# A change to a kernel

A Trainium2 kernel in Tile. Each change is traced through the code before it is run; then its result is given, and at the end why.

## The inputs

From the reference program:

~~~python
kernel_name = 'mk_cond_resid_d2_seqx_r4_e79b26'
~~~

The reference program's inputs, by name, type and shape:

~~~text
x: float32 [2, 1024, 256]
cond_1024: float32 [2, 256]
L0_cond_W_in: float32 [256, 256]
L0_cond_b_in: float32 [256]
L0_cond_Wih0: float32 [768, 256]
L0_cond_Whh0: float32 [768, 256]
L0_cond_bih0: float32 [768]
L0_cond_bhh0: float32 [768]
L0_cond_Wih1: float32 [768, 256]
L0_cond_Whh1: float32 [768, 256]
L0_cond_bih1: float32 [768]
L0_cond_bhh1: float32 [768]
L0_cond_W_out: float32 [256, 256]
L0_cond_b_out: float32 [256]
L0_cond_W_gate: float32 [256, 256]
L0_cond_b_gate: float32 [256]
L1_cond_router_W: float32 [512, 8]
L1_cond_router_bias: float32 [8]
L1_cond_w1: float32 [256, 512]
L1_cond_w3: float32 [256, 512]
L1_cond_w2: float32 [512, 256]
L1_cond_W1e: float32 [8, 256, 256]
L1_cond_W2e: float32 [8, 256, 256]
~~~

## The kernel

This version passes the check below. Parts that the changes do not touch are left out, as marked.

~~~python
from contextlib import ExitStack
import concourse.bass as bass
import concourse.tile as tile
from concourse import mybir
from concourse.masks import make_identity
from concourse._compat import with_exitstack
FP = mybir.dt.float32
BF = mybir.dt.bfloat16
I32 = mybir.dt.int32
F16 = mybir.dt.float16
AF = mybir.ActivationFunctionType
ALU = mybir.AluOpType
AX = mybir.AxisListType
PSUM = bass.MemoryType.PSUM
P = 128
B = 2
T = 1024
D = 256
KD = D // P
N = B * T
HS = 512
KS = HS // P
E = 8
Q = 4
U = D // Q
WIDE = 6 * U + 8
R = P // Q
J = R // B
S = T // J
AHEAD = (64, 44)
TOL = 2.0**-18
TB = 512
MB = 256
NT = N // P
BIG = 3.0e38
NB = 2 * NT + E - 1
IDS = 8
NW = -(-NB // IDS)
EARLY = 2
B_IN, B_OUT, B_GATE, COND, RBIAS = 0, 2, 4, 6, 10
PACKED = 18
@with_exitstack
def gru_moe(ctx, tc, xT, vec, bias, w_in, wih0, whh0, wih1, whh1, w_out, w_gate, router, w1, w3, w2, w1e, w2e, out):
    nc = tc.nc
    const = ctx.enter_context(tc.tile_pool(name="const", bufs=1))
    def weights(src, k, m, name, pool=const):
        t = pool.tile([P, k, m], FP, name=name)
        nc.sync.dma_start(out=t, in_=src.rearrange("(k p) m -> p k m", p=P))
        return t
    def by_sum(ps):
        return ps[:, 0 : 6 * U].rearrange("p (u c) -> p c u", c=6)
    def cols(i):
        return slice(R * i, R * (i + 1))
    vec_sb = const.tile([P, PACKED], FP, name="vec_sb")
    nc.scalar.dma_start(out=vec_sb, in_=vec)
    w_in_sb = weights(w_in, KD, D, "w_in_sb")
    x_sb = const.tile([P, KD, N], FP, name="x_sb")
    xT_v = xT.rearrange("(k p) n -> p k n", p=P)
    def load_x(n0):
        for k in range(KD):
            nc.sync.dma_start(out=x_sb[:, k, n0 : n0 + TB], in_=xT_v[:, k, n0 : n0 + TB])
    load_x(0)
    hs1 = const.tile([P, KD, N], FP, name="h1")
    count = const.tile([P, 1], I32, name="count")
    ones = const.tile([P, 1], FP, name="ones")
    nc.vector.memset(ones, 1.0)
    warm = const.tile([P, 1], FP, name="warm")
    nc.scalar.activation(warm, ones, AF.Sigmoid)
    mix_bias = const.tile([P, KD, B], FP, name="mix_bias")
    for k in range(KD):
        nc.vector.tensor_scalar(
            mix_bias[:, k, :],
            vec_sb[:, COND + k * B : COND + (k + 1) * B],
            vec_sb[:, B_IN + k : B_IN + k + 1],
            None,
            ALU.add,
        )
    class Steps:
        def __init__(self, stack, tag, on_pe, less_z):
            def pool(name, **kw):
                return stack.enter_context(tc.tile_pool(name=name + tag, **kw))
            self.gru_only = gru_only = pool("gru_only", bufs=1)
            self.edge = edge = pool("edge", bufs=1)
            self.step_pool = pool("step", bufs=3)
            self.p_step, self.p_mix = pool("p_step", bufs=1, space=PSUM), pool("p_mix", bufs=2, space=PSUM)
            self.sums, self.rows, self.states, self.starts, self.start_rows = ({} for _ in range(5))
            both = []
            for layer in range(2):
                t = edge.tile([P, 2, 3, U], FP, name=f"both{layer}")
                for q in range(Q):
                    nc.scalar.dma_start(
                        out=t[cols(q)].rearrange("p i g u -> p (i g u)"),
                        in_=bias[layer, q : q + 1, :].to_broadcast([R, 2 * 3 * U]),
                    )
                both.append(t)
            wih0_sb = weights(wih0, KD, 3 * D, "wih0_sb", gru_only)
            whh0_sb = weights(whh0, KD, 3 * D, "whh0_sb", gru_only)
            wih1_sb = weights(wih1, KD, 3 * D, "wih1_sb", gru_only)
            whh1_sb = weights(whh1, KD, 3 * D, "whh1_sb", gru_only)
            self.wih, self.whh = (wih0_sb, wih1_sb), (whh0_sb, whh1_sb)
            if less_z:
                for t, i, engine in (
                    (wih0_sb, 1, nc.vector),
# ... lines 104 to 106 left out
                ):
                    part = t.rearrange("p k (q g u) -> p (k q) g u", q=Q, g=3)[:, :, i, :]
                    engine.tensor_scalar(part, part, -1.0, None, ALU.mult)
            self.picks = gru_only.tile([P, Q, R], BF, name="picks")
            nc.gpsimd.memset(self.picks, 0.0)
            for q in range(Q):
                nc.gpsimd.memset(self.picks[32 * q : 32 * q + 3, q, :], 1.0)
            upto = gru_only.tile([P, 3], FP, name="upto")
# ... lines 115 to 118 left out
            only = gru_only.tile([P, 3], FP, name="only")
            nc.vector.tensor_copy(only, upto)
            nc.vector.tensor_tensor(only[:, 1:3], upto[:, 1:3], upto[:, 0:2], ALU.subtract)
            self.parts, self.sum_bias = {}, []
            for layer in range(2):
                bt = gru_only.tile([P, 4, U], FP, name=f"bt{layer}")
                self.sum_bias.append(bt)
                nc.vector.tensor_copy(bt[:, 0, :], both[layer][:, 1, 2, :])
                nc.vector.tensor_tensor(bt[:, 1:3, :], both[layer][:, 0, 0:2, :], both[layer][:, 1, 0:2, :], ALU.add)
                nc.vector.tensor_copy(bt[:, 3, :], both[layer][:, 0, 2, :])
                if less_z:
                    nc.vector.tensor_scalar(bt[:, 2, :], bt[:, 2, :], -1.0, None, ALU.mult)
                if layer not in on_pe:
                    continue
                part = gru_only.tile([P, 4, U], BF, name=f"part{layer}")
                for i in range(3):
                    rounded = edge.tile([P, 4, U], BF, name=f"rounded{layer}{i}")
                    nc.vector.tensor_copy(rounded, bt)
                    if i < 2:
                        rest = edge.tile([P, 4, U], FP, name=f"rest{layer}{i}")
                        nc.vector.tensor_tensor(rest, bt, rounded, ALU.subtract)
                        bt = rest
                    if i == 0:
                        nc.vector.tensor_scalar(part, rounded, only[:, 0:1], None, ALU.mult)
                    else:
                        nc.vector.scalar_tensor_tensor(part, rounded, only[:, i : i + 1], part, ALU.mult, ALU.add)
                self.parts[layer] = part
            self.mixed_pool = pool("mixed", bufs=2)
        def mix(self, n0):
            mixed = self.mixed_pool.tile([P, KD, MB], FP, name="mixed")
            def piece(m):
                ps = self.p_mix.tile([P, MB], FP, name="ps_mix")
                def products():
                    for k in range(KD):
                        ins = nc.tensor.matmul(
                            out=ps,
                            lhsT=w_in_sb[:, k, m * P : (m + 1) * P],
                            rhs=x_sb[:, k, n0 : n0 + MB],
                            start=(k == 0),
                            stop=(k == KD - 1),
                        )
                        if k == 0:
                            tc.keep_in_program_order(ins)
                def rest():
                    of = ps.rearrange("p (s b j) -> p s b j", b=B, j=J)
                    to = mixed[:, m, :].rearrange("p (s b j) -> p s b j", b=B, j=J)
                    for b in range(B):
                        tc.keep_in_program_order(
                            nc.scalar.activation(
                                to[:, :, b, :], of[:, :, b, :], AF.Tanh, bias=mix_bias[:, m, b : b + 1]
                            )
                        )
                return products, rest
            return mixed, [piece(m) for m in range(KD)]
        def times_input(self, layer, out, given, start):
            for k in range(KD):
                for q in range(Q):
                    ins = nc.tensor.matmul(
                        out=out[cols(q), :, :],
                        lhsT=given(k),
                        rhs=self.wih[layer][:, k, q * 3 * U : (q + 1) * 3 * U].rearrange("p (g u) -> p g u", g=3),
                        start=start and k == 0,
                        stop=start and k == KD - 1,
                        tile_position=(0, 32 * q),
                    )
                    if start and k == 0 and q == 0:
                        tc.keep_in_program_order(ins)
        def begin(self, layer, given):
            ps = self.sums[layer] = self.p_step.tile([P, WIDE], FP, name=f"ps_step{layer}", bufs=2)
            for q in range(Q):
                nc.tensor.matmul(
                    out=by_sum(ps)[cols(q), 0:4, :],
                    lhsT=self.picks[:, q, :],
                    rhs=self.parts[layer],
                    start=True,
                    stop=False,
                    tile_position=(0, 32 * q),
                )
            self.times_input(layer, by_sum(ps)[:, 1:4, :], given, False)
        def add_state(self, layer, given_by_act=False):
            for k in range(KD):
                for q in range(Q):
                    nc.tensor.matmul(
                        out=by_sum(self.sums[layer])[cols(q), 0:3, :],
                        lhsT=self.states[layer][:, k, :],
                        rhs=self.whh[layer][:, k, q * 3 * U : (q + 1) * 3 * U].rearrange("p (g u) -> p g u", g=3),
                        start=False,
                        stop=(k == KD - 1),
                        tile_position=(0, 32 * q),
                        skip_group_check=given_by_act,
                    )
        def finish(self, layer, to):
            ps, h = self.sums[layer], self.rows[layer]
            def new(name, width=U):
                return self.step_pool.tile([P, width], FP, name=f"{name}{layer}")
            a, s, n, zh, zn, row = (new(name) for name in ("a", "s", "n", "zh", "zn", "row"))
            sums = by_sum(ps)
            r, z = new("r"), new("z")
            nc.scalar.activation(r, sums[:, 1, :], AF.Sigmoid)
            nc.scalar.activation(z, sums[:, 2, :], AF.Sigmoid)
            nc.vector.tensor_tensor(a, sums[:, 0, :], r, ALU.mult)
            nc.vector.tensor_tensor(s, a, sums[:, 3, :], ALU.add)
            nc.scalar.activation(n, s, AF.Tanh)
            nc.vector.tensor_tensor(zh, z, h, ALU.mult)
            nc.vector.scalar_tensor_tensor(zn, z, 1.0, n, ALU.subtract, ALU.mult)
            nc.vector.tensor_tensor(row, zh, zn, ALU.subtract)
            nc.vector.transpose(to, row)
            self.rows[layer], self.states[layer] = row, to
        def finish_scanned(self, layer, to, tick):
            ps, h = self.sums[layer], self.rows[layer]
            sums = by_sum(ps)
            gates = self.gates[layer][tick % 2]
            nc.scalar.activation(gates[:, :, :, 1], sums[:, 1:3, :], AF.Sigmoid)
            s = ps[:, 4 : 4 + 6 * U : 3]
            nc.vector.tensor_tensor_scan(
                s,
                gates[:, 0, :, :].rearrange("p u i -> p (u i)"),
                ps[:, 0 : 6 * U : 3],
                0.0,
                ALU.mult,
                ALU.add,
            )
            n = self.n_pool.tile([P, U, 2], FP, name=f"n{layer}")
            nc.scalar.activation(n[:, :, 0], s[:, 1 : 2 * U : 2], AF.Tanh, scale=-1.0)
            tc.keep_in_program_order(
                nc.vector.scalar_tensor_tensor(n[:, :, 1], gates[:, 1, :, 1], 1.0, h, ALU.subtract, ALU.mult)
            )
            row = self.step_pool.tile([P, U, 2], FP, name=f"row{layer}")
            nc.vector.tensor_tensor_scan(
                row.rearrange("p u i -> p (u i)"),
                gates[:, 1, :, :].rearrange("p u i -> p (u i)"),
                n.rearrange("p u i -> p (u i)"),
                0.0,
                ALU.mult,
                ALU.subtract,
            )
            nc.vector.transpose(to, row[:, :, 1])
            self.rows[layer], self.states[layer] = row[:, :, 1], to
    later = {}
    def load_later():
        for name, src, k, m in (
            ("w_gate", w_gate, KD, D),
            ("w_out", w_out, KD, D),
            ("router", router, 2 * KD, E),
            ("w1", w1, KD, HS),
            ("w3", w3, KD, HS),
            ("w2", w2, KS, D),
            ("w1e", w1e, E * KD, D),
            ("w2e", w2e, E * KD, D),
        ):
            later[name] = weights(src, k, m, name + "_sb")
    with ExitStack() as stack:
        g = Steps(stack, "", on_pe=(1,), less_z=True)
        g.gates = [
            [g.gru_only.tile([P, 2, U, 2], FP, name=f"gates{layer}{i}") for i in range(2)] for layer in range(2)
        ]
        for pair in g.gates:
            for t in pair:
                nc.gpsimd.memset(t, 0.0)
        g.n_pool = g.step_pool
        for n0 in range(TB, N, TB):
            load_x(n0)
        load_later()
        edge = g.edge
        h0_pool = stack.enter_context(tc.tile_pool(name="h0", bufs=4))
        p_in = stack.enter_context(tc.tile_pool(name="p_in", bufs=2, space=PSUM))
        zero_state = g.gru_only.tile([P, KD, R], FP, name="zero_state")
        nc.vector.memset(zero_state, 0.0)
        zero_row = g.gru_only.tile([P, U], FP, name="zero_row")
        nc.vector.memset(zero_row, 0.0)
        inputs = g.gru_only.tile([P, S, 4, U], FP, name="inputs")
        nc.vector.tensor_copy(inputs[:, :, 0, :], g.sum_bias[0][:, 0, :].unsqueeze(1).to_broadcast([P, S, U]))
        def input_pair(i):
            ps = p_in.tile([P, 2, 4, U], FP, name="ps_in")
            def piece(j):
                def products():
                    at = (i + j) * R % MB
                    mixed = mixes[(i + j) * R // MB]
                    g.times_input(
                        0, ps[:, j, 1:4, :], lambda k: mixed[:, k, at : at + R], True
                    )
                def rest():
                    if j:
                        tc.keep_in_program_order(
                            nc.vector.tensor_tensor(
                                inputs[:, i : i + 2, 1:4, :],
                                ps[:, :, 1:4, :],
                                g.sum_bias[0][:, 1:4, :].unsqueeze(1).to_broadcast([P, 2, 3, U]),
                                ALU.add,
                            )
                        )
                return products, rest
            return [piece(j) for j in range(2)]
        banks = [g.p_step.tile([P, WIDE], FP, name=f"ps_step0{i}") for i in range(2)]
        zeros = g.gru_only.tile([P, 6 * U], BF, name="zeros")
        nc.vector.memset(zeros, 0.0)
        for bank in banks:
            for q in range(Q):
                nc.tensor.matmul(
                    out=bank[cols(q), 0 : 6 * U],
                    lhsT=zeros[:, 0:R],
                    rhs=zeros,
                    start=True,
                    stop=True,
                    tile_position=(0, 32 * q),
                )
        def given(layer, name, end):
            t = edge.tile([P, KD, R], FP, name=f"{name}{layer}")
            nc.gpsimd.memset(t, 0.0)
            for b in range(B):
                nc.vector.tensor_copy(t[:, :, b * J + 1 : (b + 1) * J], end[:, :, b * J : (b + 1) * J - 1])
            return t
        def turned(state, name):
            t = edge.tile([P, U], FP, name=name)
            nc.vector.transpose(t, state.rearrange("p k r -> p (k r)"))
            return t
        def fit(layer):
            off = edge.tile([P, KD, R], FP, name=f"off{layer}")
            nc.vector.tensor_tensor(off, given(layer, "end", g.states[layer]), g.starts[layer], ALU.subtract)
            off = turned(off, f"off_row{layer}")
            most = edge.tile([P, 2], FP, name=f"most{layer}")
            nc.vector.tensor_reduce(most[:, 0:1], off, AX.X, ALU.max, apply_absolute_value=True)
            nc.vector.tensor_reduce(most[:, 1:2], g.start_rows[layer], AX.X, ALU.max, apply_absolute_value=True)
            t = edge.tile([P, 1], FP, name=f"fit{layer}")
            nc.vector.scalar_tensor_tensor(t, most[:, 1:2], TOL, most[:, 0:1], ALU.mult, ALU.is_ge)
            return t
        def position(layer, tick):
            return tick - AHEAD[0] - layer
        def runs(layer, tick):
            return -AHEAD[layer] <= position(layer, tick) < S
        begun = set()
        def begin_at(layer, tick):
            if not runs(layer, tick) or (layer, tick) in begun:
                return
            begun.add((layer, tick))
            if layer:
                fed = h0[tick - 1]
                g.begin(1, lambda k: fed[:, k, :])
            else:
                g.sums[0] = banks[tick % 2]
                nc.scalar.copy(by_sum(banks[tick % 2])[:, 0:4, :], inputs[:, position(0, tick) % S, :, :])
        fits, h0 = [], {}
        mixes = {}
        def mix_pieces():
            for i, n0 in enumerate(range(0, N, MB)):
                mixes[i], pieces = g.mix(n0)
                yield from pieces
        def input_pieces():
            for i in range(0, S, 2):
                yield from input_pair(i)
        mixing, making = mix_pieces(), input_pieces()
        def take(pieces, n):
            return [p for _, p in zip(range(n), pieces)]
        def work_of(tick):
            alone = AHEAD[0] - AHEAD[1]
            if tick < alone:
                return take(mixing, 2) if tick % 4 == 2 else take(making, 2)
            if tick < alone + 4:
                return take(mixing, 1)
            return take(making, 1)
        def do(pieces, part):
            for piece in pieces:
                piece[part]()
        for piece in take(mixing, 2) + take(making, 4):
            for part in piece:
                part()
        last = None
        for tick in range(AHEAD[0] + S + 1):
            now = [layer for layer in range(2) if runs(layer, tick)]
            for layer in now:
                if layer not in g.states:
                    g.states[layer], g.rows[layer] = zero_state, zero_row
                elif position(layer, tick) == 0:
                    g.starts[layer] = g.states[layer] = given(layer, "start", g.states[layer])
                    g.start_rows[layer] = g.rows[layer] = turned(g.starts[layer], f"start_row{layer}")
            for layer in now:
                begin_at(layer, tick)
                g.add_state(layer, layer == 0)
                work = work_of(tick) if layer == 0 else []
                do(work, 0)
                if last is not None:
                    begin_at(*last)
                if layer:
                    to = hs1[:, :, cols(position(1, tick) % S)]
                else:
                    to = h0[tick] = h0_pool.tile([P, KD, R], FP, name="h0")
                g.finish_scanned(layer, to, tick)
                do(work, 1)
                last = (layer, tick + 1)
                if len(now) == 1:
                    begin_at(*last)
            for layer in now:
                if position(layer, tick) == S - 1:
                    fits.append(fit(layer))
        nc.vector.tensor_tensor(fits[0], fits[0], fits[1], ALU.mult)
        ps = g.p_mix.tile([P, 1], FP, name="ps_fit", tag="ps_mix")
        nc.tensor.matmul(out=ps[0:1, :], lhsT=fits[0], rhs=ones, start=True, stop=True)
        nc.vector.tensor_copy(count[0:1, :], ps[0:1, :])
    gate = const.tile([P, KD, B], FP, name="gate")
    with tc.tile_pool(name="p_gate", bufs=1, space=PSUM) as p_gate:
        ps = p_gate.tile([P, KD, B], FP, name="ps_gate")
        for m in range(KD):
            for k in range(KD):
                nc.tensor.matmul(
                    out=ps[:, m, :],
                    lhsT=later["w_gate"][:, k, m * P : (m + 1) * P],
# ... lines 425 to 428 left out
        for m in range(KD):
            nc.scalar.activation(gate[:, m, :], ps[:, m, :], AF.Sigmoid, bias=vec_sb[:, B_GATE + m : B_GATE + m + 1])
        nc.vector.tensor_scalar(gate, gate, 1.0, None, ALU.add)
    ident = const.tile([P, P], FP, name="ident")
    make_identity(nc, ident)
    cond_b = const.tile([P, KD, P // R, B, J], FP, name="cond_b")
    for k in range(KD):
        for b in range(B):
            i = COND + k * B + b
            nc.vector.tensor_copy(
                cond_b[:, k, :, b, :], vec_sb[:, i : i + 1].unsqueeze(2).to_broadcast([P, P // R, J])
            )
    moe(tc, "", hs1, x_sb, gate, cond_b, ident, vec_sb, later, out)
    n_fit = nc.values_load(count[0:1, 0:1], min_val=0, max_val=P)
    with tc.If(n_fit < P):
        with ExitStack() as stack:
            g = Steps(stack, "_turn", on_pe=(0, 1), less_z=False)
            for n0 in range(0, N, TB):
                load_x(n0)
            all_mixed = g.gru_only.tile([P, KD, N], FP, name="all_mixed")
            for n0 in range(0, N, MB):
                mixed, pieces = g.mix(n0)
                for piece in pieces:
                    for part in piece:
                        part()
                nc.vector.tensor_copy(all_mixed[:, :, n0 : n0 + MB], mixed)
            turn_rows = [g.edge.tile([P, U], FP, name=f"turn_row{layer}") for layer in range(2)]
            turn_states = [g.edge.tile([P, KD, R], FP, name=f"turn_state{layer}") for layer in range(2)]
            column = g.edge.tile([P, KD, R], FP, name="column")
            for t in (*turn_rows, *turn_states, column):
                nc.vector.memset(t, 0.0)
            with tc.For_i(0, T, 1) as t:
                chunk = t >> (S.bit_length() - 1)
                chunk.max_val = J - 1
# ... lines 463 to 466 left out
                for layer in range(2):
                    g.rows[layer], g.states[layer] = turn_rows[layer], turn_states[layer]
                    g.begin(layer, lambda k: (column, turn_states[0])[layer][:, k, :])
                    g.add_state(layer)
                    g.finish(layer, turn_states[layer])
                    nc.vector.tensor_copy(turn_rows[layer], g.rows[layer])
                for b in range(B):
                    for k in range(KD):
                        nc.vector.tensor_copy(hs1[:, k, bass.ds(n + b * J, 1)], turn_states[1][:, k, b : b + 1])
        moe(tc, "_turn", hs1, x_sb, gate, cond_b, ident, vec_sb, later, out)
@with_exitstack
def moe(ctx, tc, tag, h1, x_sb, gate, cond_b, ident, vec_sb, later, out):
# ... lines 479 to 482 left out
    def pool(name, **kw):
        return tc.tile_pool(name=name + tag, **kw)
# ... lines 485 to 487 left out
    route = ctx.enter_context(pool("route", bufs=1))
    rows = ctx.enter_context(pool("rows", bufs=32))
    p_any = ctx.enter_context(pool("p_any", bufs=7, space=PSUM))
    p_few = ctx.enter_context(pool("p_few", bufs=1, space=PSUM))
    x1 = x_sb
    base = post.tile([P, NT, D], FP, name="base")
    given = dram.tile([N, D], FP, name="given")
    back = dram.tile([NB * P, D], FP, name="back")
    more = post.tile([P, KS - KD, N], FP, name="more")
    def hid(m, n):
        return h1[:, m, n] if m < KD else more[:, m - KD, n]
    def bank(name):
        return p_any.tile([P, TB], FP, name=name, tag="bank")
    few = p_few.tile([P, TB], FP, name="few")
# ... lines 502 to 506 left out
    def ramp(name, columns, step, per_partition=0, dtype=FP):
        t = route.tile([P, columns], I32, name=name + "_i")
        nc.gpsimd.iota(t, pattern=[[step, columns]], base=0, channel_multiplier=per_partition)
        f = route.tile([P, columns], dtype, name=name)
        nc.gpsimd.tensor_copy(f, t)
        return f
# ... lines 513 to 516 left out
    before = route.tile([P, P], BF, name="before")
# ... lines 518 to 521 left out
    every = route.tile([P, P], BF, name="every")
    nc.gpsimd.memset(every, 1.0)
    running = route.tile([P, E, NT], FP, name="running")
    nc.gpsimd.memset(running, 1.0)
    nc.gpsimd.memset(running[:, :, 0:1], 0.0)
    adding = route.tile([P, E], FP, name="adding")
    nc.gpsimd.memset(adding, 1.0)
    power = route.tile([P, IDS], FP, name="power")
    for i in range(IDS):
        nc.gpsimd.memset(power[:, i : i + 1], float(8**i))
    owner = route.tile([P, NW, IDS], FP, name="owner")
    nc.gpsimd.memset(owner, 0.0)
    for k in range(KD):
        nc.tensor.matmul(
            out=of_cond,
            lhsT=cond_b[:, k, :, :, :].rearrange("p s b j -> p (s b j)"),
# ... lines 538 to 541 left out
    context = route.tile([P, E], FP, name="context")
    nc.vector.tensor_copy(context, of_cond)
    for blk in range(N // TB):
        n0 = blk * TB
        gated = wk.tile([P, KD, TB], FP, name="gated")
        for k in range(KD):
            nc.vector.tensor_tensor(
                gated[:, k, :].rearrange("p (s b j) -> p s b j", b=B, j=J),
                h1[:, k, n0 : n0 + TB].rearrange("p (s b j) -> p s b j", b=B, j=J),
                gate[:, k, :].unsqueeze(1).unsqueeze(3).to_broadcast([P, TB // R, B, J]),
                ALU.mult,
            )
        for m in range(KD):
            ps = bank("ps_x1")
            for k in range(KD):
                nc.tensor.matmul(
                    out=ps,
                    lhsT=w_out_sb[:, k, m * P : (m + 1) * P],
# ... lines 560 to 563 left out
            nc.vector.scalar_tensor_tensor(
# ... lines 565 to 567 left out
                x_sb[:, m, n0 : n0 + TB],
                ALU.add,
                ALU.add,
            )
        for j in range(n0 // P, (n0 + TB) // P):
            for k in range(KD):
                nc.tensor.matmul(
                    out=logits[:, j, :],
                    lhsT=x1[:, k, j * P : (j + 1) * P],
# ... lines 577 to 580 left out
        for j in range(n0 // P, (n0 + TB) // P, 2):
            ps = bank("ps_tok").rearrange("p (i d) -> p i d", i=2)
            for i in range(2):
                for k in range(KD):
                    nc.tensor.transpose(ps[:, i, k * P : (k + 1) * P], x1[:, k, (j + i) * P : (j + i + 1) * P], ident)
            nc.scalar.copy(base[:, j : j + 2, :], ps)
        nc.sync.dma_start(
            out=given[n0 : n0 + TB, :].rearrange("(j p) d -> p j d", p=P), in_=base[:, n0 // P : (n0 + TB) // P, :]
        )
    def rt(name, *shape, dtype=FP):
        return route.tile([P, *(shape or (NT, E))], dtype, name=name)
    def wide(t):
        return t.to_broadcast([P, NT, E])
    iota = expert.unsqueeze(1).to_broadcast([P, NT, E])
    raw = rt("raw")
    nc.vector.tensor_tensor(raw, logits, context.unsqueeze(1).to_broadcast([P, NT, E]), ALU.add)
    s = rt("s")
    nc.scalar.activation(s, raw, AF.Sigmoid)
    sel = rt("sel")
    nc.vector.tensor_tensor(sel, s, vec_sb[:, RBIAS : RBIAS + E].unsqueeze(1).to_broadcast([P, NT, E]), ALU.add)
    chosen = []
    for i in range(2):
        top = rt(f"top{i}", NT, 1)
        nc.vector.tensor_reduce(top, sel, AX.X, ALU.max)
        at = rt(f"at{i}")
        nc.vector.tensor_tensor(at, sel, wide(top), ALU.is_equal)
        place = rt(f"place{i}")
        nc.vector.scalar_tensor_tensor(place, iota, float(E), at, ALU.subtract, ALU.mult)
        first = rt(f"first{i}", NT, 1)
        nc.vector.tensor_reduce(first, place, AX.X, ALU.min)
        nc.vector.tensor_scalar(first, first, float(E), None, ALU.add)
        one = rt(f"one{i}")
        nc.vector.tensor_tensor(one, iota, wide(first), ALU.is_equal)
        chosen.append(one)
        if i == 0:
            rest = rt("rest")
            nc.vector.scalar_tensor_tensor(rest, one, -BIG, sel, ALU.mult, ALU.add)
            sel = rest
    both = rt("both", dtype=BF)
    nc.vector.tensor_tensor(both, chosen[0], chosen[1], ALU.add)
    for to, which in ((ps_all.rearrange("p (e t) -> p e t", e=E), every), (ps_before, before)):
        nc.tensor.matmul(out=to, lhsT=which, rhs=both.rearrange("p t e -> p e t"), start=True, stop=True)
    upto = rt("upto", E, NT)
    nc.vector.tensor_tensor_scan(
        upto.rearrange("p e t -> p (e t)"), running.rearrange("p e t -> p (e t)"), ps_all, 0.0, ALU.mult, ALU.add
    )
    whole = rt("whole", E, dtype=I32)
    nc.vector.tensor_scalar(whole, upto[:, :, NT - 1], float(P - 1), None, ALU.add)
    nc.vector.tensor_scalar(whole, whole, -P, None, ALU.bitwise_and)
    size = rt("size", E)
    nc.vector.tensor_copy(size, whole)
    end = rt("end", E)
    nc.vector.tensor_tensor_scan(end, adding, size, 0.0, ALU.mult, ALU.add)
    start = rt("start", E)
    nc.vector.tensor_tensor(start, end, size, ALU.subtract)
    slot = rt("slot", E, NT)
    nc.vector.tensor_tensor(slot, upto, ps_all.rearrange("p (e t) -> p e t", e=E), ALU.subtract)
    nc.vector.tensor_tensor(slot, slot, ps_before, ALU.add)
    nc.vector.tensor_tensor(slot, slot, start.unsqueeze(2).to_broadcast([P, E, NT]), ALU.add)
    slot_of = rt("slot_of", 2, NT)
    for c in range(2):
        own = rt(f"own{c}")
        nc.vector.tensor_tensor(own, chosen[c], slot.rearrange("p e t -> p t e"), ALU.mult)
        nc.vector.tensor_reduce(slot_of[:, c, :].unsqueeze(2), own, AX.X, ALU.add)
    slots = rt("slots", 2, NT, dtype=I32)
    nc.vector.tensor_copy(slots, slot_of)
    block = rt("block", 2, NT, dtype=I32)
    nc.vector.tensor_scalar(block, slots, -P, None, ALU.bitwise_and)
    high = rt("high", 2, NT)
    nc.vector.tensor_copy(high, block)
    low = rt("low", 2, NT)
    nc.vector.tensor_tensor(low, slot_of, high, ALU.subtract)
    in_block = rt("in_block", 2, NT, NB, dtype=F16)
    at_lane = rt("at_lane", 2, NT, P, dtype=F16)
    for c in range(2):
        nc.vector.tensor_tensor(
            in_block[:, c, :, :],
            block_start.unsqueeze(1).to_broadcast([P, NT, NB]),
            high[:, c, :].unsqueeze(2).to_broadcast([P, NT, NB]),
            ALU.is_equal,
        )
        nc.vector.tensor_tensor(
            in_block[:, c, :, :],
            in_block[:, c, :, :],
            token.unsqueeze(2).to_broadcast([P, NT, NB]),
            ALU.mult,
        )
        nc.vector.tensor_tensor(
            at_lane[:, c, :, :],
            lane.unsqueeze(1).to_broadcast([P, NT, P]),
            low[:, c, :].unsqueeze(2).to_broadcast([P, NT, P]),
            ALU.is_equal,
        )
    for c in range(2):
        for t in range(NT):
            nc.tensor.matmul(
                out=ps_pick,
                lhsT=at_lane[:, c, t, :],
# ... lines 679 to 719 left out
    def shared_hidden(blk):
        n0 = blk * TB
        for m in range(KS):
# ... lines 723 to 732 left out
            sig = wk.tile([P, TB], FP, name="sig")
            nc.scalar.activation(sig, pa, AF.Sigmoid)
            silu = wk.tile([P, TB], FP, name="silu")
# ... lines 736 to 739 left out
    def turned(of, name):
        ps = bank("ps_" + name)[:, 0:D].rearrange("p (k r) -> p k r", k=KD)
        for k in range(KD):
            nc.tensor.transpose(ps[:, k, :], of[:, k * P : (k + 1) * P], ident)
        t = wk.tile([P, KD, P], FP, name=name, bufs=3)
        nc.vector.tensor_copy(t, ps)
        return t
    def product(of, weights_sb, e, name):
        ps = bank("ps_" + name)[:, 0:D]
        for k in range(KD):
            nc.tensor.matmul(
                out=ps,
                lhsT=of[:, k, :],
                rhs=weights_sb[:, bass.ds(e * KD + k, 1), :],
                start=(k == 0),
                stop=(k == KD - 1),
            )
        return ps
# ... lines 758 to 773 left out
    def fetch(i):
        xg = rows.tile([P, D], FP, name="xg", tag="row")
        nc.gpsimd.indirect_dma_start(
            out=xg,
            out_offset=None,
            in_=given[:, :],
            in_offset=bass.IndirectOffsetOnAxis(ap=pick[:, i : i + 1], axis=0),
        )
        xT[i] = turned(xg, "xT")
    def first(i):
        ps = product(xT.pop(i), w1e_sb, owner_of(i), "h")
        he[i] = wk.tile([P, D], FP, name="he", bufs=3)
        nc.scalar.activation(he[i], ps, AF.Gelu)
    def second(i):
        ps = product(hT.pop(i), w2e_sb, owner_of(i), "y")
        y = wk.tile([P, D], FP, name="y", bufs=3)
        nc.scalar.copy(y, ps)
        nc.sync.dma_start(out=back[i * P : (i + 1) * P, :], in_=y)
    def turn(i):
        hT[i] = turned(he.pop(i), "hT")
    for i in range(-3, NB + 1):
        for do, at in ((first, i + 1), (second, i - 1), (turn, i), (fetch, i + 3)):
# ... lines 796 to 799 left out
    for j in range(NT):
        ps = bank("ps_s")[:, 0:D]
# ... lines 802 to 806 left out
        o = wk.tile([P, D], FP, name="o")
        for c in range(2):
            yb = rows.tile([P, D], FP, name="yb", tag="row")
# ... lines 810 to 819 left out
def kernel(**inputs):
# ... lines 821 to 823 left out
    a = {name: np.asarray(v) for name, v in inputs.items()}
    def cols(v):
        return v.reshape(-1, P).T
    def quarters(v, order=(0, 1, 2)):
        return v.reshape(-1, 3, Q, U)[:, list(order)].swapaxes(1, 2).reshape(-1, 3 * D)
    def states(v):
        return v.reshape(Q, KD, R, -1).swapaxes(0, 1).reshape(D, -1)
    vec = np.concatenate(
# ... lines 832 to 836 left out
    def wih(i):
        return quarters(a[f"L0_cond_Wih{i}"].T)
    def whh(i):
        return states(quarters(a[f"L0_cond_Whh{i}"].T, (2, 0, 1)))
    bias = np.stack(
        [np.concatenate([quarters(a[f"L0_cond_b{n}{i}"]).reshape(Q, 3 * U) for n in ("ih", "hh")], 1) for i in range(2)]
    )
    given = {
        "xT": a["x"].reshape(B, J, S, D).transpose(3, 2, 0, 1).reshape(D, N),
        "vec": vec,
        "bias": bias,
        "w_in": a["L0_cond_W_in"].T,
        "wih0": wih(0),
# ... lines 850 to 863 left out
    for name, v in given.items():
        v = np.ascontiguousarray(v)
        arrays[f"in_{name}"] = v
        args.append(nc.dram_tensor(f"in_{name}", v.shape, mybir.dt.from_np(v.dtype), kind="ExternalInput").ap())
    args.append(nc.dram_tensor("out_dram", (N, D), FP, kind="ExternalOutput").ap())
# ... lines 869 to 873 left out
~~~

## The check

Each version is built for the chip and then run in the instruction-level simulator with its race detector on. The run must end, and the outputs must be finite and agree with the reference within bounds. A version can fail by a data race, a semaphore race, a deadlock, NaN or inf, wrong values, a read of memory that it has not written, or a refusal by the build. The simulator fills memory that was never written with NaN and refuses most reads of bytes that still belong to an earlier tile. Tile gives a tile its slot at its first write; tiles of one tag take their slots in the order in which the code first writes them, while other ready work may be reordered; a deadlock over slots is found when the kernel is built.

## Change 1, to the kernel above

~~~diff
--- before.py
+++ after.py
@@ -28,6 +28,7 @@
 J = R // B
 S = T // J
 AHEAD = (64, 44)
+LAG = 2
 TOL = 2.0**-18
 TB = 512
 MB = 256
@@ -150,39 +151,32 @@
                 ps = self.p_mix.tile([P, MB], FP, name="ps_mix")
                 def products():
                     for k in range(KD):
-                        ins = nc.tensor.matmul(
+                        nc.tensor.matmul(
                             out=ps,
                             lhsT=w_in_sb[:, k, m * P : (m + 1) * P],
                             rhs=x_sb[:, k, n0 : n0 + MB],
                             start=(k == 0),
                             stop=(k == KD - 1),
                         )
-                        if k == 0:
-                            tc.keep_in_program_order(ins)
                 def rest():
                     of = ps.rearrange("p (s b j) -> p s b j", b=B, j=J)
                     to = mixed[:, m, :].rearrange("p (s b j) -> p s b j", b=B, j=J)
                     for b in range(B):
-                        tc.keep_in_program_order(
-                            nc.scalar.activation(
-                                to[:, :, b, :], of[:, :, b, :], AF.Tanh, bias=mix_bias[:, m, b : b + 1]
-                            )
-                        )
+                        nc.scalar.activation(to[:, :, b, :], of[:, :, b, :], AF.Tanh, bias=mix_bias[:, m, b : b + 1])
                 return products, rest
             return mixed, [piece(m) for m in range(KD)]
-        def times_input(self, layer, out, given, start):
+        def times_input(self, layer, out, given, start, given_by_act=False):
             for k in range(KD):
                 for q in range(Q):
-                    ins = nc.tensor.matmul(
+                    nc.tensor.matmul(
                         out=out[cols(q), :, :],
                         lhsT=given(k),
                         rhs=self.wih[layer][:, k, q * 3 * U : (q + 1) * 3 * U].rearrange("p (g u) -> p g u", g=3),
                         start=start and k == 0,
                         stop=start and k == KD - 1,
                         tile_position=(0, 32 * q),
+                        skip_group_check=given_by_act,
                     )
-                    if start and k == 0 and q == 0:
-                        tc.keep_in_program_order(ins)
         def begin(self, layer, given):
             ps = self.sums[layer] = self.p_step.tile([P, WIDE], FP, name=f"ps_step{layer}", bufs=2)
             for q in range(Q):
@@ -224,7 +218,7 @@
             nc.vector.tensor_tensor(row, zh, zn, ALU.subtract)
             nc.vector.transpose(to, row)
             self.rows[layer], self.states[layer] = row, to
-        def finish_scanned(self, layer, to, tick):
+        def finish_scanned(self, layer, to, tick, after_n, between):
             ps, h = self.sums[layer], self.rows[layer]
             sums = by_sum(ps)
             gates = self.gates[layer][tick % 2]
@@ -238,11 +232,11 @@
                 ALU.mult,
                 ALU.add,
             )
-            n = self.n_pool.tile([P, U, 2], FP, name=f"n{layer}")
+            n = self.step_pool.tile([P, U, 2], FP, name=f"n{layer}")
             nc.scalar.activation(n[:, :, 0], s[:, 1 : 2 * U : 2], AF.Tanh, scale=-1.0)
-            tc.keep_in_program_order(
-                nc.vector.scalar_tensor_tensor(n[:, :, 1], gates[:, 1, :, 1], 1.0, h, ALU.subtract, ALU.mult)
-            )
+            after_n()
+            nc.vector.scalar_tensor_tensor(n[:, :, 1], gates[:, 1, :, 1], 1.0, h, ALU.subtract, ALU.mult)
+            between()
             row = self.step_pool.tile([P, U, 2], FP, name=f"row{layer}")
             nc.vector.tensor_tensor_scan(
                 row.rearrange("p u i -> p (u i)"),
@@ -268,14 +262,13 @@
         ):
             later[name] = weights(src, k, m, name + "_sb")
     with ExitStack() as stack:
-        g = Steps(stack, "", on_pe=(1,), less_z=True)
+        g = Steps(stack, "", on_pe=(), less_z=True)
         g.gates = [
             [g.gru_only.tile([P, 2, U, 2], FP, name=f"gates{layer}{i}") for i in range(2)] for layer in range(2)
         ]
         for pair in g.gates:
             for t in pair:
                 nc.gpsimd.memset(t, 0.0)
-        g.n_pool = g.step_pool
         for n0 in range(TB, N, TB):
             load_x(n0)
         load_later()
@@ -288,31 +281,19 @@
         nc.vector.memset(zero_row, 0.0)
         inputs = g.gru_only.tile([P, S, 4, U], FP, name="inputs")
         nc.vector.tensor_copy(inputs[:, :, 0, :], g.sum_bias[0][:, 0, :].unsqueeze(1).to_broadcast([P, S, U]))
-        def input_pair(i):
-            ps = p_in.tile([P, 2, 4, U], FP, name="ps_in")
-            def piece(j):
-                def products():
-                    at = (i + j) * R % MB
-                    mixed = mixes[(i + j) * R // MB]
-                    g.times_input(
-                        0, ps[:, j, 1:4, :], lambda k: mixed[:, k, at : at + R], True
-                    )
-                def rest():
-                    if j:
-                        tc.keep_in_program_order(
-                            nc.vector.tensor_tensor(
-                                inputs[:, i : i + 2, 1:4, :],
-                                ps[:, :, 1:4, :],
-                                g.sum_bias[0][:, 1:4, :].unsqueeze(1).to_broadcast([P, 2, 3, U]),
-                                ALU.add,
-                            )
-                        )
-                return products, rest
-            return [piece(j) for j in range(2)]
-        banks = [g.p_step.tile([P, WIDE], FP, name=f"ps_step0{i}") for i in range(2)]
+        def input_piece(i):
+            ps = p_in.tile([P, 3, U], FP, name="ps_in")
+            def products():
+                at = i * R % MB
+                mixed = mixes[i * R // MB]
+                g.times_input(0, ps, lambda k: mixed[:, k, at : at + R], True)
+            def rest():
+                nc.vector.tensor_tensor(inputs[:, i, 1:4, :], ps, g.sum_bias[0][:, 1:4, :], ALU.add)
+            return products, rest
+        banks = [[g.p_step.tile([P, WIDE], FP, name=f"ps_step{layer}{i}") for i in range(2)] for layer in range(2)]
         zeros = g.gru_only.tile([P, 6 * U], BF, name="zeros")
         nc.vector.memset(zeros, 0.0)
-        for bank in banks:
+        for bank in banks[0] + banks[1]:
             for q in range(Q):
                 nc.tensor.matmul(
                     out=bank[cols(q), 0 : 6 * U],
@@ -343,20 +324,19 @@
             nc.vector.scalar_tensor_tensor(t, most[:, 1:2], TOL, most[:, 0:1], ALU.mult, ALU.is_ge)
             return t
         def position(layer, tick):
-            return tick - AHEAD[0] - layer
+            return tick - AHEAD[0] - LAG * layer
         def runs(layer, tick):
             return -AHEAD[layer] <= position(layer, tick) < S
-        begun = set()
-        def begin_at(layer, tick):
-            if not runs(layer, tick) or (layer, tick) in begun:
-                return
-            begun.add((layer, tick))
-            if layer:
-                fed = h0[tick - 1]
-                g.begin(1, lambda k: fed[:, k, :])
-            else:
-                g.sums[0] = banks[tick % 2]
-                nc.scalar.copy(by_sum(banks[tick % 2])[:, 0:4, :], inputs[:, position(0, tick) % S, :, :])
+        def prepare(layer, tick):
+            if runs(layer, tick):
+                nc.scalar.copy(
+                    by_sum(banks[layer][tick % 2])[:, 0:4, :],
+                    g.sum_bias[1] if layer else inputs[:, position(0, tick) % S, :, :],
+                )
+        def feed(tick):
+            if runs(1, tick):
+                fed = h0[tick - LAG]
+                g.times_input(1, by_sum(banks[1][tick % 2])[:, 1:4, :], lambda k: fed[:, k, :], False, True)
         fits, h0 = [], {}
         mixes = {}
         def mix_pieces():
@@ -364,52 +344,53 @@
                 mixes[i], pieces = g.mix(n0)
                 yield from pieces
         def input_pieces():
-            for i in range(0, S, 2):
-                yield from input_pair(i)
+            for i in range(S):
+                yield input_piece(i)
         mixing, making = mix_pieces(), input_pieces()
         def take(pieces, n):
             return [p for _, p in zip(range(n), pieces)]
         def work_of(tick):
-            alone = AHEAD[0] - AHEAD[1]
-            if tick < alone:
-                return take(mixing, 2) if tick % 4 == 2 else take(making, 2)
-            if tick < alone + 4:
-                return take(mixing, 1)
-            return take(making, 1)
+            return take(in_turn, 1 if runs(1, tick) else 2)
         def do(pieces, part):
             for piece in pieces:
                 piece[part]()
+        def pieces_in_turn():
+            for _ in range(MB // R, S, MB // R):
+                for which in (mixing, making, mixing, *[making] * (MB // R - 1)):
+                    yield from take(which, 1)
+            yield from making
         for piece in take(mixing, 2) + take(making, 4):
             for part in piece:
                 part()
-        last = None
-        for tick in range(AHEAD[0] + S + 1):
-            now = [layer for layer in range(2) if runs(layer, tick)]
-            for layer in now:
-                if layer not in g.states:
-                    g.states[layer], g.rows[layer] = zero_state, zero_row
-                elif position(layer, tick) == 0:
-                    g.starts[layer] = g.states[layer] = given(layer, "start", g.states[layer])
-                    g.start_rows[layer] = g.rows[layer] = turned(g.starts[layer], f"start_row{layer}")
-            for layer in now:
-                begin_at(layer, tick)
-                g.add_state(layer, layer == 0)
-                work = work_of(tick) if layer == 0 else []
-                do(work, 0)
-                if last is not None:
-                    begin_at(*last)
-                if layer:
-                    to = hs1[:, :, cols(position(1, tick) % S)]
-                else:
-                    to = h0[tick] = h0_pool.tile([P, KD, R], FP, name="h0")
-                g.finish_scanned(layer, to, tick)
-                do(work, 1)
-                last = (layer, tick + 1)
-                if len(now) == 1:
-                    begin_at(*last)
-            for layer in now:
-                if position(layer, tick) == S - 1:
-                    fits.append(fit(layer))
+        in_turn = pieces_in_turn()
+        prepare(0, 0)
+        with tc.manual_schedule():
+            for tick in range(AHEAD[0] + S + LAG):
+                now = [layer for layer in range(2) if runs(layer, tick)]
+                for layer in now:
+                    if layer not in g.states:
+                        g.states[layer], g.rows[layer] = zero_state, zero_row
+                    elif position(layer, tick) == 0:
+                        g.starts[layer] = g.states[layer] = given(layer, "start", g.states[layer])
+                        g.start_rows[layer] = g.rows[layer] = turned(g.starts[layer], f"start_row{layer}")
+                work = work_of(tick)
+                for layer in now:
+                    g.sums[layer] = banks[layer][tick % 2]
+                    g.add_state(layer, True)
+                    if layer == 0:
+                        do(work, 0)
+                        to = h0[tick] = h0_pool.tile([P, KD, R], FP, name="h0")
+                        g.finish_scanned(0, to, tick, lambda: prepare(0, tick + 1), lambda: do(work, 1))
+                    else:
+                        feed(tick + 1)
+                        to = hs1[:, :, cols(position(1, tick) % S)]
+                        g.finish_scanned(1, to, tick, lambda: prepare(1, tick + LAG), lambda: None)
+                if 1 not in now:
+                    prepare(1, tick + LAG)
+                    feed(tick + 1)
+                for layer in now:
+                    if position(layer, tick) == S - 1:
+                        fits.append(fit(layer))
         nc.vector.tensor_tensor(fits[0], fits[0], fits[1], ALU.mult)
         ps = g.p_mix.tile([P, 1], FP, name="ps_fit", tag="ps_mix")
         nc.tensor.matmul(out=ps[0:1, :], lhsT=fits[0], rhs=ones, start=True, stop=True)
~~~

### Trace

1. The diff, in order.
 - `LAG = 2`: layer 1 trails layer 0 by two ticks.
 - `mix`, `times_input`: `keep_in_program_order` calls go; `times_input` gains `given_by_act`, feeding `skip_group_check`.
 - `finish_scanned`: callbacks `after_n`, `between`; `n` comes from `step_pool`.
 - `on_pe=()`; `g.n_pool` removed.
 - `input_pair` becomes `input_piece`, `ps_in` is `[P, 3, U]`.
 - `banks` becomes two layers by two tiles, all zeroed by matmul.
 - `position` uses `LAG`; `begin_at` becomes `prepare` and `feed`.
 - `pieces_in_turn`; the tick loop moves inside `tc.manual_schedule()`.

2. PSUM space. `WIDE` = 392 floats = 1568 bytes, one bank. `banks` takes 4, `ps_mix` 2, `ps_in` (768 bytes) 2: eight banks exactly. `ps_step1` with `bufs=2` in `begin` is not reached by this `g`, since the tick loop no longer calls `begin`. `ps_fit` has tag `ps_mix`. Eight of eight fit. SBUF shrinks: `part1`, three `rounded1*` and two `rest1*` disappear.

3. Tick range. S = 64. Layer 0: `-64 <= tick-64 < 64`, ticks 0..127. Layer 1: `-44 <= tick-66 < 64`, ticks 22..129. `range(AHEAD[0] + S + LAG)` is 0..129, so the last tick of layer 1 is covered, and `fit(1)` comes at 129, `fit(0)` at 127. `fits[0]` and `fits[1]` both exist.

4. Is each layer 1 bank prepared, fed, then used? Tick 20: `if 1 not in now` gives `prepare(1, 22)` into `banks[1][0]`. Tick 21: `prepare(1, 23)` into `banks[1][1]`, then `feed(22)` with `h0[20]`. Tick 22: `add_state(1)`, then `feed(23)` with `h0[21]`, then `prepare(1, 24)`. Middle, tick 66: `add_state` on bank 0, `feed(67)` with `h0[65]` into bank 1, prepared at tick 65. End: tick 128 does `feed(129)` with `h0[127]`; `prepare(1, 130)` and `feed(130)` are stopped by `runs`. Every bank gets bias, input and state once.

5. `prepare(1, tick + LAG)` targets the very bank that this tick's `finish_scanned` is using. Can it overwrite live sums? The readers are the sigmoid on `sums[:, 1:3, :]`, the scan reading `ps[:, 0:384:3]`, and the tanh on `s[:, 1:2U:2]`. `after_n()` stands after the tanh; what follows reads `gates`, `n`, `h`, `row` only. The copy is on ScalarE behind the tanh, and the tanh already depends on the scan. Closed by the place of `after_n()`.

6. For layer 0, `prepare(0, tick + 1)` writes the other bank, last used at tick-1. At 127, `runs(0, 128)` is false. `prepare(0, 0)` precedes the loop and reads `inputs[:, 0]`, whose rows 1 to 3 are made by the first `making` piece.

7. Do matmuls with `start=False` add onto the ScalarE bias? The Trainium skill says in its PSUM page that engine writes leave `has_written` alone and a matmul adds where the bit is set. The loop `for bank in banks[0] + banks[1]` runs a `start=True` matmul of zeros over columns 0..383 in all four quadrants, so the bits are set; no later `start=True` matmul touches these banks. `feed` writes c = 1..3 and `add_state` c = 0..2, inside that range. Column 385, the scan's last output, is never a matmul target. `feed` and `add_state(layer, True)` both skip the group check.

8. Is the bias itself right? `self.sum_bias.append(bt)` comes before `if layer not in on_pe: continue`; the z row is negated in place by `less_z` before that. The old `part` was split from the same `bt`, laid out as `[4, U]`. `g.sum_bias[1]` therefore has equal order and sign, in full fp32. The left-out lines 104 to 106 hold weight signs, unchanged.

9. Piece counts. Upfront: 2 mixing, 4 making. `range(8, 64, 8)` has 7 trips of 2 mixing and 8 making, then 4 making: 16 mixing = 8 blocks × 2, and 64 making. Does a product precede its `mixed`? First trip: (M, k4), (M, k5), (k6, k7), (k8, k9), (k10, k11). `mixes[1]` is complete after tick 1, k8 runs at tick 3. Slot reuse: `mixes[2]` first writes at tick 5, while k7, last reader of `mixes[0]`, was at tick 2.

10. Is `inputs[p]` made before `prepare(0, p)` at tick p-1, given that `between` comes after `after_n`? The rest of piece p must fall by tick p-2. k4: tick 0. k11: index 9, tick 4. From tick 22 one piece per tick: index 44 onward; k43 is index 49, tick 27; k59 is index 69, tick 47; k63 is index 73, tick 51, against limit 61. All early enough. `work` taken without layer 0 would be lost, but that happens only at 128 and 129, when the generator is empty.

11. Slots under fixed order. `ps_in`: a pair's products are followed by their rests before the next pair. `h0` has 4 slots; h0[t] is read by `add_state` at t+1, by `feed(t+2)` at t+1, and by `given` at t+1, before h0[t+4]. `row` is read one tick later with three slots. Does the fixed order form a cycle? Each wait (PE on the prior transpose, ScalarE on PE, VectorE on ScalarE, `prepare` on earlier bank readers) points to an earlier program line, so none forms.

12. Restart. Tick 64: layer 0 start from `h0[63]`. Tick 66: layer 1 start from `hs1[:, :, cols(63)]`, written at tick 65, and fed by `h0[64]`, position 0 of layer 0. Positions match, and warm-up lengths remain 64 and 44.

13. The `_turn` path still has `on_pe=(0, 1)`, `begin`, and defaults in `times_input`; it never calls `finish_scanned`. Its `mix` loses only ordering hints; data dependencies stay with Tile.

14. Weighing. The riskiest access is `prepare(1, tick + LAG)` writing the bank in use; it is closed by standing after `nc.scalar.activation(n[:, :, 0], ...)`. What is left is the builder's behaviour in `manual_schedule`. No printed line gives a fault, so a pass is forecast.

Verdict before the run: it passes the check (chance of passing: 87 in 100).

### Result

The version passed the check.

## Why change 1 passed

A near version deadlocked:

~~~text
DeadlockException: Deadlock detected!
Tile mixed_1066 (needed by I-1086, InstActivation from kernel.py::165) is waiting for a slot of tag 'mixed' (without tag= or offset=, a tile's tag is its name) of pool 'mixed' (bufs=2); all of that tag's slots are held by mixed_770, mixed_913.
If the tiles on a line above must be live at the same time, raise bufs= for their tag or give some of them another tag.
  line 849, in kernel: with tile.TileContext(nc) as tc:
~~~

From that version to this one:

~~~diff
--- before.py
+++ after.py
@@ -351,16 +351,17 @@
             return [p for _, p in zip(range(n), pieces)]
         def work_of(tick):
-            alone = AHEAD[0] - AHEAD[1] + LAG
-            if tick < alone:
-                return take(mixing, 2) if tick % 4 == 2 else take(making, 2)
-            if tick < alone + 4:
-                return take(mixing, 1)
-            return take(making, 1)
+            return take(in_turn, 1 if runs(1, tick) else 2)
         def do(pieces, part):
             for piece in pieces:
                 piece[part]()
+        def pieces_in_turn():
+            for _ in range(MB // R, S, MB // R):
+                for which in (mixing, making, mixing, *[making] * (MB // R - 1)):
+                    yield from take(which, 1)
+            yield from making
         for piece in take(mixing, 2) + take(making, 4):
             for part in piece:
                 part()
+        in_turn = pieces_in_turn()
         prepare(0, 0)
         with tc.manual_schedule():
~~~

The easiest place to break was the two-slot tag `mixed`. Inside `tc.manual_schedule()` each engine's written order is presumably fixed, so block t's first write must not stand, on ScalarE, ahead of work that a reader of block t-2 depends on; it is safe if every such reader stands earlier in the code. In this version, seven trips of `pieces_in_turn` each take 2 mixing and 8 making pieces. Trip t starts after making piece 8t-5, while block t-2 is last read by piece 8t-9, so the slot is free. Block t's first reader, piece 8t, is the fifth making piece of the trip, after both mixing pieces.

The near version used `alone` = 22. By tick 21 it had mixed blocks 0 to 5 and issued 4 + 17 × 2 = 38 making pieces, 0 to 37. Ticks 22 to 25 then took only mixing. Block 6 needed block 4's slot, but pieces 38 and 39, which read block 4, came from tick 26 on. The message says `mixed_1066` waits while `mixed_770` and `mixed_913` hold both slots; these are likely blocks 6, 4 and 5.

The deciding rule comes from the message (two slots, both held) and the code's order. The kernel before the change also mixes block 6 early, with 34 making pieces issued. It had no `tc.manual_schedule()`, but it did mark the mix activations and the first matmul of each piece with `tc.keep_in_program_order`, so the printed code does not show what protected it.

The trace in hindsight. The forecast was right. Step 9 decided it: it checked that piece 7, last reader of `mixes[0]`, stands at tick 2 and `mixes[2]` at tick 5. It tested only that one reuse, but the same order repeats in trips 2 to 7, the six that reuse a slot. Step 10's indices and ticks recount correctly, as do the 16 mixing and 64 making pieces. Step 11 cleared `ps_in`, `h0` and `row` without returning to `mixed`, the tag that broke nearby. Step 14 ranked the bank reuse by `prepare(1, tick + LAG)` as riskiest and left `manual_schedule` open; the result settles that the build accepts this order and that the simulator reports no race there. It settles nothing about the chip.

To carry over. When work moves under a fixed schedule, count for each reuse of a slot of a small pool whether the last reader of the old tile is written before the first write of the new one, especially where the rate of producing or consuming pieces changes.
